# A change to a kernel

A Trainium2 kernel in Tile for eight cores. Each change is traced through the code before it is run; then its result is given, and at the end why.

## The inputs

From the reference program:

~~~python
kernel_name = 'mk_hybrid_d1_jaxref_r4_0cd301'
~~~

The reference program's inputs, by name, type and shape, before any split over the cores:

~~~text
L0_attn_a_x: bfloat16 [8, 512, 256]
L0_attn_a_w_qkv: bfloat16 [768, 256]
L0_attn_a_w_proj: bfloat16 [256, 256]
L0_attn_b_in_proj_weight: bfloat16 [768, 256]
L0_attn_b_in_proj_bias: bfloat16 [768]
L0_attn_b_rel_pos_keys: bfloat16 [33, 256]
L0_attn_b_out_w: bfloat16 [256, 256]
L0_attn_b_out_b: bfloat16 [256]
L0_ffn_Wq: bfloat16 [256, 256]
L0_ffn_bq: bfloat16 [256]
L0_ffn_Wk: bfloat16 [256, 256]
L0_ffn_bk: bfloat16 [256]
L0_ffn_Wv: bfloat16 [256, 256]
L0_ffn_bv: bfloat16 [256]
L0_ffn_Wo: bfloat16 [256, 256]
L0_ffn_bo: bfloat16 [256]
L0_ffn_router_w: bfloat16 [256, 1]
L0_ffn_router_b: bfloat16 [1]
L0_ffn_W1: bfloat16 [4, 256, 1024]
L0_ffn_b1: bfloat16 [4, 1024]
L0_ffn_W2: bfloat16 [4, 1024, 256]
L0_ffn_b2: bfloat16 [4, 256]
L0_ffn_ln1_g: bfloat16 [256]
L0_ffn_ln1_b: bfloat16 [256]
L0_ffn_ln2_g: bfloat16 [256]
L0_ffn_ln2_b: bfloat16 [256]
~~~

## The kernel

This version passes the check below. Lines that stand in the diff are not repeated here, as marked.

~~~python
import concourse.bass as bass
import concourse.tile as tile
from concourse import mybir
F32 = mybir.dt.float32
F16 = mybir.dt.float16
BF = mybir.dt.bfloat16
I32 = mybir.dt.int32
ACTF = mybir.ActivationFunctionType
# ... lines 9 to 15 stand in the diff
    return ap.rearrange("p (h d) -> p h d", d=16)
def flat(ap):
    return ap.rearrange("p a b -> p (a b)")
class Net:
    def __init__(self, tc, ins, outs):
        self.tc, self.nc = tc, tc.nc
        self.ins = {k[3:]: v[tuple(slice(None) for _ in v.shape)] for k, v in ins.items()}
        self.out = outs[0][:, :, :]
    def mm_tile(self, shape, dtype=F32):
        return self.psum.tile(shape, dtype, name="mm", tag="mm", bufs=2)
    def load(self):
        nc, c, ins = self.nc, self.const, self.ins
# ... lines 28 to 34 stand in the diff
        nc.sync.dma_start(out=self.xb[1][:], in_=xin[1])
        nc.scalar.dma_start(out=self.wa_nat[:, 4:6], in_=wsrc[:, 4:6])
        nc.sync.dma_start(out=self.xb[2][:], in_=xin[2])
        nc.sync.dma_start(out=self.xb[3][:], in_=xin[3])
        self.wpa_nat = c.tile([128, 2, 256], BF, name="wpa_nat")
        nc.sync.dma_start(out=self.wpa_nat[:], in_=ins["attn_a_w_proj"].rearrange("(i p) c -> p i c", p=128))
        self.wf_nat = {}
        for n in "qkv":
            t = c.tile([128, 2, 256], BF, name="wf" + n)
            nc.sync.dma_start(out=t[:], in_=ins["ffn_W" + n].rearrange("(i p) o -> p i o", p=128))
            self.wf_nat[n] = t
        ib = ins["attn_b_in_proj_bias"].unsqueeze(0)
        self.brow = c.tile([1, 4, 256], BF, name="brow")
        for k, src in enumerate((ins["ffn_bq"].unsqueeze(0), ins["ffn_bk"].unsqueeze(0), ib[:, 0:256], ib[:, 256:512])):
            nc.sync.dma_start(out=self.brow[:, k, :], in_=src)
        def bc(name, src, n=256):
            t = c.tile([128, n], BF, name=name)
            nc.sync.dma_start(out=t[:], in_=src.partition_broadcast(128))
            return t
        self.bvf = bc("bvf", ins["ffn_bv"])
        self.wof = c.tile([128, 4, 256], BF, name="wof")
        nc.gpsimd.memset(self.wof[:], 0.0)
        src = ins["ffn_Wo"].rearrange("(i j d) o -> j d i o", i=4, j=4, d=16)
        for j in range(4):
            nc.sync.dma_start(out=self.wof[32 * j:32 * j + 16, :, :], in_=src[j])
        nc.sync.dma_start(out=self.wof[16:17, 0, :], in_=ins["ffn_bo"].unsqueeze(0))
        self.g1 = bc("g1", ins["ffn_ln1_g"])
        self.b1n = bc("b1n", ins["ffn_ln1_b"])
        self.rw = bc("rw", ins["ffn_router_w"].rearrange("a b -> (a b)"))
        self.rb = bc("rb", ins["ffn_router_b"], 1)
        self.b1nat = c.tile([32, 128], BF, name="b1nat")
        nc.sync.dma_start(out=self.b1nat[:], in_=ins["ffn_b1"].rearrange("e (f p) -> (e f) p", p=128))
        self.b2row = c.tile([1, 4, 256], BF, name="b2row")
        nc.sync.dma_start(out=self.b2row[:], in_=ins["ffn_b2"].unsqueeze(0))
        self.w1 = c.tile([128, 4, 2, 1024], BF, name="w1")
        self.w2 = c.tile([128, 4, 8, 256], BF, name="w2")
        for e in range(4):
            nc.sync.dma_start(out=self.w1[:, e], in_=ins["ffn_W1"][e].rearrange("(a p) f -> p a f", p=128))
# ... lines 73 to 79 stand in the diff
        self.bvb = bc("bvb", ins["attn_b_in_proj_bias"][512:768])
        self.rel_nat = c.tile([33, 4, 32], BF, name="rel_nat")
        nc.gpsimd.memset(self.rel_nat[:], 0.0)
        for h in range(4):
            nc.sync.dma_start(out=self.rel_nat[:, h, 0:16], in_=ins["attn_b_rel_pos_keys"][:, 0:16])
        self.ob_row_src = ins["attn_b_out_b"].unsqueeze(0)
    def consts(self):
        nc, c = self.nc, self.const
        self.id_bf = c.tile([128, 128], BF, name="id_bf")
        self.id_h = c.tile([128, 128], F16, name="id_h")
        for t in (self.id_bf, self.id_h):
            nc.vector.memset(t[:], 0.0)
            nc.gpsimd.affine_select(out=t[:], in_=t[:], pattern=[[-1, 128]], compare_op=ALU.not_equal, fill=1.0, base=0, channel_multiplier=1)
        self.tri = c.tile([128, 128], BF, name="tri")
        nc.vector.memset(self.tri[:], 1.0)
        nc.gpsimd.affine_select(out=self.tri[:], in_=self.tri[:], pattern=[[1, 128]], compare_op=ALU.is_ge, fill=0.0, base=0, channel_multiplier=-1)
        self.ones_row = c.tile([1, 128], BF, name="ones_row")
        nc.vector.memset(self.ones_row[:], 1.0)
        self.zrow = c.tile([1, 512], BF, name="zrow")
        nc.vector.memset(self.zrow[:], 0.0)
        self.ones_col = c.tile([128, 1], F16, name="ones_col")
        nc.vector.memset(self.ones_col[:], 1.0)
        self.eps = c.tile([128, 1], F32, name="eps")
        nc.vector.memset(self.eps[:], 1e-5)
        self.mhalf = c.tile([128, 1], F32, name="mhalf")
        nc.vector.memset(self.mhalf[:], -0.5)
        self.c512 = c.tile([128, 1], F32, name="c512")
        nc.vector.memset(self.c512[:], 512e-14)
    def transposed(self, nat, i0):
        ps = self.mm_tile([128, 2, 256], BF)
        for a in range(2):
            for i in range(2):
                self.nc.tensor.transpose(ps[:, a, i * 128:(i + 1) * 128], nat[:, i0 + i, a * 128:(a + 1) * 128], self.id_bf[:])
        return ps
    def padded_qk(self, nat, i0, name, copy):
        nc = self.nc
        w = self.const.tile([128, 2, 16, 32], BF, name=name)
        nc.vector.memset(w[:], 0.0)
        ps = self.transposed(nat, i0)
        for a in range(2):
            copy(w[:, a, :, 0:16], heads(ps[:, a]))
        return w
    def plain_v(self, nat, name):
        w = self.const.tile([128, 2, 256], BF, name=name)
        ps = self.transposed(nat, 4)
        self.nc.vector.tensor_copy(w[:], ps[:])
# ... lines 126 to 132 stand in the diff
        wo = c.tile([128, 4, 256], BF, name=name)
        ps = self.mm_tile([128, 4, 256], BF)
        for i in range(4):
            for a in range(2):
                nc.tensor.transpose(ps[:, i, a * 128:(a + 1) * 128], flat(npad[:, a, 4 * i:4 * i + 4, :]), self.id_bf[:])
        nc.vector.tensor_copy(wo[:], ps[:])
        if bias is not None:
            nc.sync.dma_start(out=wo[16:17, 0, :], in_=bias)
        return wo
    def prep_a(self):
        nc = self.nc
        self.wq_a = self.padded_qk(self.wa_nat, 0, "wq_a", nc.vector.tensor_copy)
        self.wk_a = self.padded_qk(self.wa_nat, 2, "wk_a", nc.scalar.copy)
        self.wv_a = self.plain_v(self.wa_nat, "wv_a")
    def prep_ffn(self):
        nc, c = self.nc, self.const
        self.wo_a = self.padded_out_proj(self.wpa_nat, "wo_a", None)
        self.wq_f = c.tile([128, 2, 16, 32], BF, name="wq_f")
        self.wk_f = c.tile([128, 2, 16, 32], BF, name="wk_f")
        for t, n in ((self.wq_f, "q"), (self.wk_f, "k")):
            nc.gpsimd.memset(t[:], 0.0)
# ... lines 154 to 160 stand in the diff
        for w in range(4):
            for i in range(4):
                nc.tensor.matmul(ps[:, w * 4 + i:w * 4 + i + 1], lhsT=flat(bpad[:, w, 4 * i:4 * i + 4, :]), rhs=self.ones_row[:, 0:1], start=True, stop=True)
        self.bcol = c.tile([128, 4, 4], F32, name="bcol")
        nc.vector.tensor_copy(self.bcol[:], ps[:].rearrange("p (w i) -> p w i", i=4))
    def prep_moe(self):
        nc, c = self.nc, self.const
        ps = self.mm_tile([128, 32], BF)
        nc.tensor.transpose(ps[:], self.b1nat[:], self.id_bf[0:32, 0:32])
        b1c = c.tile([128, 4, 8], BF, name="b1c")
        nc.vector.tensor_copy(b1c[:], ps[:].rearrange("p (e f) -> p e f", f=8))
        self.nb1 = c.tile([128, 4, 8], F32, name="nb1")
        nc.vector.tensor_scalar(self.nb1[:], b1c[:], -1.0, None, ALU.mult)
        self.crow = c.tile([1, 4, 256], F16, name="crow")
        for e in range(4):
            ps = self.mm_tile([1, 256])
            for f in range(8):
                nc.tensor.matmul(ps[:], lhsT=b1c[:, e, f:f + 1], rhs=self.w2[:, e, f, :], start=f == 0, stop=f == 7)
            nc.vector.tensor_tensor(self.crow[:, e, :], ps[:], self.b2row[:, e, :], ALU.add)
    def prep_b(self):
        nc, c = self.nc, self.const
        self.wq_b = self.padded_qk(self.wb_nat, 0, "wq_b", nc.vector.tensor_copy)
        self.wk_b = self.padded_qk(self.wb_nat, 2, "wk_b", nc.vector.tensor_copy)
        self.wv_b = self.plain_v(self.wb_nat, "wv_b")
# ... lines 185 to 218 stand in the diff
        mv, r = self.stats(src)
        self.nc.vector.tensor_scalar(dst, src, mv[:, 0:1], r[:], ALU.subtract, ALU.mult)
# ... lines 221 to 229 stand in the diff
        ps = self.mm_tile([128, 2, 128], F16)
        for a in range(2):
# ... lines 232 to 242 stand in the diff
                    nc.tensor.matmul(ps[:, i, :], lhsT=flat(w[:, a, 4 * i:4 * i + 4, :]), rhs=xT[:, a, :], start=a == 0, stop=a == 1)
            if b is None:
                if n == "k":
                    nc.scalar.copy(dst[:], ps[:])
# ... lines 247 to 256 stand in the diff
        if bv is None:
            nc.vector.tensor_copy(va[:, :, 0:16], heads(ps[:]))
# ... lines 259 to 269 stand in the diff
            nc.scalar.activation(l[:], l[:], ACTF.Exp, scale=-1.0)
            nc.vector.tensor_tensor(OT[:], o[:], l[:], ALU.mult)
        else:
            nc.scalar.activation(l[:], ssh[:], ACTF.Ln, scale=1.0 + 512e-8, bias=self.c512[:])
            nc.scalar.activation(l[:], l[:], ACTF.Exp, scale=-1.0)
            nc.vector.scalar_tensor_tensor(ssh[:], ssh[:], 1e-6, vs8[:].unsqueeze(2).to_broadcast([128, 4, 128]), ALU.add, ALU.mult)
# ... lines 276 to 303 stand in the diff
        ps = self.mm_tile([128, 256])
# ... lines 305 to 363 stand in the diff
        nc.vector.tensor_copy(ki[:], key[:])
        nc.vector.tensor_copy(kf[:], ki[:])
        nc.vector.tensor_tensor(up[:], kf[:], key[:], ALU.is_gt)
        nc.vector.tensor_tensor(ki[:], kf[:], up[:], ALU.subtract)
        nc.vector.tensor_single_scalar(ki[:], ki[:], 3, ALU.bitwise_and)
        msk = sm.tile([128, 4], F32, name="msk")
        for e in range(4):
# ... lines 371 to 500 stand in the diff
        tc.sbuf_pool(name="const", bufs=1) as const,
# ... lines 502 to 509 stand in the diff
        net.run()
~~~

## The check

Each version is built for the chip and then run in the instruction-level simulator with its race detector on. The run must end, and the outputs must be finite and agree with the reference within bounds. A version can fail by a data race, a semaphore race, a deadlock, NaN or inf, wrong values, a read of memory that it has not written, or a refusal by the build. The simulator fills memory that was never written with NaN and refuses most reads of bytes that still belong to an earlier tile. Tile gives a tile its slot at its first write; tiles of one tag take their slots in the order in which the code first writes them, while other ready work may be reordered; a deadlock over slots is found when the kernel is built.

## Change 1, to the kernel above

~~~diff
--- before.py
+++ after.py
@@ -9,7 +9,7 @@
 ALU = mybir.AluOpType
 GROUPS = [list(range(8))]
 NT = 4
-BIG = float(2 ** 20)
+SEL = 128.0
 def input_shard_spec():
     return {"L0_attn_a_x": (("core_a", "core_b", "hbm"), None, None)}
 def heads(ap):
@@ -28,7 +28,7 @@
         xin = ins["attn_a_x"][0].rearrange("(i p) f -> i p f", p=128)
         self.x = [c.tile([128, 256], F32, name=f"x{t}") for t in range(NT)]
         self.xb = [c.tile([128, 256], BF, name=f"xb{t}") for t in range(NT)]
-        self.wa_nat = c.tile([128, 6, 256], BF, name="wa_nat")
+        self.wa_nat = c.tile([128, 6, 256], BF, name="wa_nat", tag="w_nat")
         wsrc = ins["attn_a_w_qkv"].rearrange("(i p) c -> p i c", p=128)
         nc.sync.dma_start(out=self.xb[0][:], in_=xin[0])
         nc.scalar.dma_start(out=self.wa_nat[:, 0:4], in_=wsrc[:, 0:4])
@@ -73,7 +73,7 @@
             nc.sync.dma_start(out=self.w2[:, e], in_=ins["ffn_W2"][e].rearrange("(a p) f -> p a f", p=128))
         self.g2 = bc("g2", ins["ffn_ln2_g"])
         self.b2n = bc("b2n", ins["ffn_ln2_b"])
-        self.wb_nat = c.tile([128, 6, 256], BF, name="wb_nat")
+        self.wb_nat = c.tile([128, 6, 256], BF, name="wb_nat", tag="w_nat")
         nc.sync.dma_start(out=self.wb_nat[:], in_=ins["attn_b_in_proj_weight"].rearrange("(i p) c -> p i c", p=128))
         self.wpb_nat = c.tile([128, 2, 256], BF, name="wpb_nat")
         nc.sync.dma_start(out=self.wpb_nat[:], in_=ins["attn_b_out_w"].rearrange("(i p) c -> p i c", p=128))
@@ -126,7 +126,7 @@
         return w
     def padded_out_proj(self, nat, name, bias):
         nc, c = self.nc, self.const
-        npad = c.tile([128, 2, 16, 32], BF, name=name + "_np")
+        npad = c.tile([128, 2, 16, 32], BF, name="npad", tag="npad")
         nc.gpsimd.memset(npad[:], 0.0)
         for a in range(2):
             nc.vector.tensor_copy(npad[:, a, :, 0:16], heads(nat[:, a]))
@@ -154,7 +154,7 @@
             for a in range(2):
                 nc.vector.tensor_copy(t[:, a, :, 0:16], heads(self.wf_nat[n][:, a]))
         self.wv_f = self.wf_nat["v"]
-        bpad = c.tile([1, 4, 16, 32], BF, name="bpad")
+        bpad = self.act.tile([1, 4, 16, 32], BF, name="bpad", tag="every", bufs=2)
         nc.gpsimd.memset(bpad[:], 0.0)
         nc.vector.tensor_copy(bpad[:, :, :, 0:16], self.brow[:].rearrange("p w (h d) -> p w h d", d=16))
         ps = self.mm_tile([128, 16])
@@ -185,34 +185,32 @@
         self.wo_b = self.padded_out_proj(self.wpb_nat, "wo_b", self.ob_row_src)
         ps = self.mm_tile([128, 34], BF)
         nc.tensor.transpose(ps[:, 0:33], self.rel_nat[:].rearrange("r h d -> r (h d)"), self.id_bf[0:33, 0:33])
-        blk = c.tile([128, 4], BF, name="blk")
-        nc.gpsimd.memset(blk[:], 1.0)
-        nc.gpsimd.affine_select(out=blk[:], in_=blk[:], pattern=[[-32, 4]], compare_op=ALU.is_ge, fill=0.0, base=0, channel_multiplier=1)
-        nc.gpsimd.affine_select(out=blk[:], in_=blk[:], pattern=[[32, 4]], compare_op=ALU.is_ge, fill=0.0, base=31, channel_multiplier=-1)
-        self.relb = c.tile([128, 4, 15], BF, name="relb")
-        nc.vector.tensor_tensor(self.relb[:], ps[:, 9:24].unsqueeze(1).to_broadcast([128, 4, 15]), blk[:].unsqueeze(2).to_broadcast([128, 4, 15]), ALU.mult)
-        self.ohf = c.tile([128, 16, 8, 16], BF, name="ohf")
-        nc.gpsimd.memset(self.ohf[:], 0.0)
-        nc.gpsimd.affine_select(out=self.ohf[:], in_=self.ohf[:], pattern=[[-8, 16], [-1, 8], [0, 16]], compare_op=ALU.not_equal, fill=1.0, base=0, channel_multiplier=1)
-        e16 = c.tile([128, 8, 16], BF, name="e16")
-        nc.gpsimd.memset(e16[:], 0.0)
-        nc.gpsimd.affine_select(out=e16[:], in_=e16[:], pattern=[[0, 8], [-1, 16]], compare_op=ALU.not_equal, fill=1.0, base=0, channel_multiplier=1)
-        self.mkr = c.tile([128, 4, 128], BF, name="mkr")
-        ev = e16[:].rearrange("p t n -> p (t n)")
-        for i in range(4):
-            nc.vector.tensor_scalar(self.mkr[:, i, :], ev, -BIG, None, ALU.mult)
-        self.mkl = c.tile([128, 128], BF, name="mkl")
-        nc.vector.memset(self.mkl[:], 0.0)
-        nc.vector.tensor_scalar(self.mkl[0:16, :], ev[0:16, :], -1.0, 1.0, ALU.mult, ALU.add)
+        rT = c.tile([128, 15], F16, name="rT")
+        nc.vector.tensor_copy(rT[:], ps[:, 9:24])
+        self.relk = c.tile([128, 8, 8, 16], F16, name="relk")
+        for t in range(8):
+            nc.gpsimd.tensor_copy(self.relk[:, t], rT[:, 7 - t:15 - t].unsqueeze(2).to_broadcast([128, 8, 16]))
+        sel = c.tile([128, 8, 16], F32, name="sel")
+        nc.gpsimd.memset(sel[:], 0.0)
+        for j in range(4):
+            nc.gpsimd.affine_select(out=sel[:], in_=sel[:], pattern=[[0, 8], [-1, 16]], compare_op=ALU.not_equal, fill=SEL, base=-32 * j - 16, channel_multiplier=1)
+        self.bsel = []
+        for w in (2, 3):
+            t = c.tile([128, 4, 128], F32, name=f"bsel{w}")
+            for i in range(4):
+                nc.vector.tensor_scalar(t[:, i], sel[:].rearrange("p t n -> p (t n)"), self.bcol[:, w, i:i + 1], None, ALU.add)
+            self.bsel.append(t)
+        self.selb = c.tile([128, 1], F32, name="selb")
+        nc.vector.memset(self.selb[:], -0.25 * SEL * SEL)
     def stats(self, src):
         nc = self.nc
         st = self.small.tile([128, 6], F32, name="st")
         mv = self.small.tile([128, 2], F32, name="mv")
-        ve = self.small.tile([128, 1], F32, name="ve")
         r = self.small.tile([128, 1], F32, name="rstd")
         nc.vector.bn_stats(st[:], src)
         nc.vector.bn_aggr(mv[:], st[:])
-        nc.gpsimd.tensor_add(ve[:], mv[:, 1:2], self.eps[:])
+        ve = self.small.tile([128, 1], F32, name="ve")
+        nc.vector.tensor_scalar(ve[:], mv[:, 1:2], 1e-5, None, ALU.add)
         nc.gpsimd.tensor_tensor(r[:], ve[:], self.mhalf[:], ALU.pow)
         return mv, r
     def ln_plain(self, src, dst):
@@ -221,9 +219,8 @@
     def ln_affine(self, src, dst, g, b):
         nc = self.nc
         mv, r = self.stats(src)
-        nc.vector.tensor_scalar(dst, src, mv[:, 0:1], r[:], ALU.subtract, ALU.mult)
-        nc.gpsimd.tensor_mul(dst, dst, g[:])
-        nc.gpsimd.tensor_add(dst, dst, b[:])
+        nc.vector.scalar_tensor_tensor(dst, src, mv[:, 0:1], g[:], ALU.subtract, ALU.mult)
+        nc.vector.scalar_tensor_tensor(dst, dst, r[:], b[:], ALU.mult, ALU.add)
     def to_feature(self, src, name):
         nc = self.nc
         xT = self.act.tile([128, 2, 128], F16, name=name, bufs=3)
@@ -232,11 +229,18 @@
             nc.tensor.transpose(ps[:, a, :], src[:, a * 128:(a + 1) * 128], self.id_h[:])
         nc.vector.tensor_copy(xT[:], ps[:])
         return xT
-    def qkv(self, xT, wq, wk, wv, bq, bk, bv, tag):
+    def new_va(self, tag, n):
+        out = []
+        for t in range(n):
+            va = self.const.tile([128, 16, 32], F16, name=f"va_{tag}{t}")
+            self.nc.gpsimd.memset(va[:, :, 16:32], 1.0)
+            out.append(va)
+        return out
+    def qkv(self, xT, wq, wk, wv, bq, bk, bv, tag, va, bufs):
         nc = self.nc
         outs = []
         for w, b, n in ((wk, bk, "k"), (wq, bq, "q")):
-            dst = self.act.tile([128, 4, 128], F16, name=n + "T", tag=n + tag, bufs=4)
+            dst = self.act.tile([128, 4, 128], F16, name=n + "T", tag=n + tag, bufs=bufs)
             ps = self.mm_tile([128, 4, 128])
             for i in range(4):
                 for a in range(2):
@@ -247,10 +251,8 @@
                 else:
                     nc.vector.tensor_copy(dst[:], ps[:])
             else:
-                nc.vector.tensor_tensor(dst[:], ps[:], b.unsqueeze(2).to_broadcast([128, 4, 128]), ALU.add)
+                nc.vector.tensor_tensor(dst[:], ps[:], b, ALU.add)
             outs.append(dst)
-        va = self.act.tile([128, 16, 32], F16, name="va", tag="v" + tag, bufs=4)
-        nc.gpsimd.memset(va[:], 1.0)
         ps = self.mm_tile([128, 256])
         for a in range(2):
             nc.tensor.matmul(ps[:], lhsT=xT[:, a, :], rhs=wv[:, a, :], start=a == 0, stop=a == 1)
@@ -259,11 +261,14 @@
         else:
             nc.vector.tensor_tensor(va[:, :, 0:16], heads(ps[:]), heads(bv[:]), ALU.add)
         return outs[1], outs[0], va
-    def normalise(self, o, vs8):
+    def normalise(self, o, part, vs8):
         nc = self.nc
         OT = self.act.tile([128, 4, 128], F16, name="OT", bufs=2)
         ssh = self.wk.tile([128, 4, 128], F32, name="ssh")
         l = self.wk.tile([128, 4, 128], F32, name="lnS")
+        if part is not None:
+            nc.vector.tensor_tensor(part[:], part[:], o[:], ALU.add)
+            o = part
         nc.vector.stream_shuffle(ssh[:], o[:], [16] * 32)
         if vs8 is None:
             nc.scalar.activation(l[:], ssh[:], ACTF.Ln)
@@ -276,28 +281,33 @@
             nc.vector.tensor_tensor(ssh[:], o[:], ssh[:], ALU.add)
             nc.vector.tensor_tensor(OT[:], ssh[:], l[:], ALU.mult)
         return OT
-    def attend(self, qT, kTs, vas, diag):
-        nc = self.nc
+    def sums_tile(self):
         o = self.psum.tile([128, 4, 128], F32, name="o", tag="o", bufs=2)
-        nc.tensor.matmul(o[:].rearrange("p i c -> p (i c)"), lhsT=self.zrow[:, 0:128], rhs=self.zrow[:], start=True, stop=False, skip_group_check=True)
-        n = len(kTs)
-        for kt in range(n):
+        first = self.nc.tensor.matmul(o[:, 0, 0:1], lhsT=self.zrow[:, 0:128], rhs=self.zrow[:, 0:1], start=True, stop=True, skip_group_check=True)
+        def gate(mm):
+            self.tc.add_manual_dep(mm.ins, first.ins.name, mybir.DependencyInfo(mybir.DependencyClass.NoSync, mybir.DependencyReason.DATA), reason="bank order")
+        return o, gate
+    def attend(self, qT, kv, diag=None):
+        nc = self.nc
+        o, gate = self.sums_tile()
+        n = len(kv)
+        for kt, (kT, va) in enumerate(kv):
             for jp in range(2):
                 s = self.psum.tile([128, 2, 4, 128], F32, name="s", tag="s", bufs=2)
                 for i in range(4):
                     for h in range(2):
                         j = 2 * jp + h
-                        sl = slice(32 * j, 32 * j + 16)
-                        nc.tensor.matmul(s[:, h, i, :], lhsT=kTs[kt][sl, i, :], rhs=qT[sl, i, :], start=True, stop=True)
+                        sl = slice(32 * j, 32 * j + 32)
+                        gate(nc.tensor.matmul(s[:, h, i, :], lhsT=kT[sl, i, :], rhs=qT[sl, i, :], start=True, stop=True))
                 p = self.pp.tile([128, 2, 4, 128], BF, name="p")
                 nc.scalar.activation(p[:], s[:], ACTF.Exp, scale=0.25)
-                if diag and kt == n - 1:
+                if diag == kt:
                     pv = p[:].rearrange("p h i c -> p (h i) c")
                     nc.vector.tensor_tensor(pv, pv, self.tri[:].unsqueeze(1).to_broadcast([128, 8, 128]), ALU.mult)
                 for i in range(4):
                     for h in range(2):
                         j = 2 * jp + h
-                        nc.tensor.matmul(o[32 * j:32 * j + 32, i, :], lhsT=vas[kt][:, 4 * i + j, :], rhs=p[:, h, i, :], start=False, stop=kt == n - 1, skip_group_check=True)
+                        nc.tensor.matmul(o[32 * j:32 * j + 32, i, :], lhsT=va[:, 4 * i + j, :], rhs=p[:, h, i, :], start=kt == 0, stop=kt == n - 1, skip_group_check=True)
         return o
     def proj_tok(self, OT, wo):
         nc = self.nc
@@ -305,59 +315,169 @@
         for i in range(4):
             nc.tensor.matmul(ps[:], lhsT=OT[:, i, :], rhs=wo[:, i, :], start=i == 0, stop=i == 3)
         return ps
-    def stage_a(self):
-        nc = self.nc
-        q, k, v = [], [], []
+    def stage_a(self, ffn):
+        nc = self.nc
+        q, kv = [], []
+        vas = self.new_va("a", NT)
         for t in range(NT):
             nc.vector.tensor_copy(self.x[t][:], self.xb[t][:])
             xn = self.act.tile([128, 256], F16, name="xn", bufs=3)
             self.ln_plain(self.x[t][:], xn[:])
             xT = self.to_feature(xn, "xT")
-            a, b, c = self.qkv(xT, self.wq_a, self.wk_a, self.wv_a, None, None, None, "a")
-            q.append(a), k.append(b), v.append(c)
+            a, b, c = self.qkv(xT, self.wq_a, self.wk_a, self.wv_a, None, None, None, "a", vas[t], 4)
+            q.append(a), kv.append((b, c))
         vs8 = self.const.tile([128, 4], F32, name="vs8")
         def vsum():
             ps = self.mm_tile([128, 4])
             for i in range(4):
                 for t in range(NT):
-                    nc.tensor.matmul(ps[:, i:i + 1], lhsT=flat(v[t][:, 4 * i:4 * i + 4, :]), rhs=self.ones_col[:], start=t == 0, stop=t == NT - 1)
+                    nc.tensor.matmul(ps[:, i:i + 1], lhsT=flat(vas[t][:, 4 * i:4 * i + 4, :]), rhs=self.ones_col[:], start=t == 0, stop=t == NT - 1)
             nc.vector.tensor_scalar(vs8[:], ps[:], 1e-8, None, ALU.mult)
-        vsum()
         for t in range(NT):
-            o = self.attend(q[t], k[:t + 1], v[:t + 1], True)
+            o = self.attend(q[t], kv[:t + 1], diag=t)
             if t == 0:
+                vsum()
                 self.prep_ffn()
-            OT = self.normalise(o, vs8)
+            OT = self.normalise(o, None, vs8)
             ps = self.proj_tok(OT, self.wo_a)
             nc.vector.tensor_tensor(self.x[t][:], self.x[t][:], ps[:], ALU.add)
-            self.ffn_pre(t)
-    def ffn_start(self):
-        self.fq, self.fk, self.fv, self.src = [], [], [], []
-    def ffn_pre(self, t):
-        nc = self.nc
-        src = self.act.tile([128, 256], F32, name="src", bufs=4)
-        self.ln_plain(self.x[t][:], src[:])
-        srch = self.act.tile([128, 256], F16, name="xn", bufs=3)
+            ffn.pre(t)
+            if t >= 1:
+                ffn.partial(t - 1)
+    def a2a(self, dst, src, stream):
+        with self.tc.collective(replica_groups=GROUPS, shared_outs=[dst[:]], sems=1, stream=stream) as cc:
+            (recv,) = cc.sems
+            inc = cc.remote_dma_broadcast_einops(dst[:], src[:], remote_sem=recv, rearrange="R (S n) f -> S (R n) f")
+            cc.wait_inc(recv, inc, acquire=[dst[:]])
+    def b_send(self, g):
+        snd = self.act.tile([128, 256], F16, name="bsnd", bufs=4)
+        self.ln_plain(self.x[g][:], snd[:])
+        rcv = self.act.tile([128, 256], F16, name="brcv", bufs=4)
+        self.a2a(rcv, snd, "fwd")
+        self.brcv[g] = rcv
+    def b_group(self, g):
+        nc = self.nc
+        xT = self.to_feature(self.brcv[g], "xT")
+        qT, kT, va = self.qkv(xT, self.wq_b, self.wk_b, self.wv_b, self.bsel[0][:], self.bsel[1][:], self.bvb, "b", self.vab[g], 2)
+        o, gate = self.sums_tile()
+        for jp in range(2):
+            s = self.psum.tile([128, 2, 4, 128], F32, name="s", tag="s", bufs=2)
+            for i in range(4):
+                for h in range(2):
+                    j = 2 * jp + h
+                    sl = slice(32 * j, 32 * j + 32)
+                    gate(nc.tensor.matmul(s[:, h, i, :], lhsT=kT[sl, i, :], rhs=qT[sl, i, :], start=True, stop=False, skip_group_check=True))
+            for t in range(8):
+                for h in range(2):
+                    j = 2 * jp + h
+                    sl = slice(32 * j, 32 * j + 16)
+                    c = slice(16 * t, 16 * t + 16)
+                    nc.tensor.matmul(s[:, h, :, c], lhsT=flat(self.relk[sl, t]), rhs=qT[sl, :, c], start=False, stop=True, skip_group_check=True)
+            p = self.pp.tile([128, 2, 4, 128], BF, name="p")
+            nc.scalar.activation(p[:], s[:], ACTF.Exp, scale=0.25, bias=self.selb[:])
+            for i in range(4):
+                for h in range(2):
+                    j = 2 * jp + h
+                    nc.tensor.matmul(o[32 * j:32 * j + 32, i, :], lhsT=va[:, 4 * i + j, :], rhs=p[:, h, i, :], start=True, stop=True, skip_group_check=True)
+        OT = self.normalise(o, None, None)
+        ps = self.proj_tok(OT, self.wo_b)
+        snd = self.act.tile([128, 256], F16, name="csnd", bufs=2)
+        nc.vector.tensor_copy(snd[:], ps[:])
+        rcv = self.act.tile([128, 256], F16, name="crcv", bufs=4)
+        self.a2a(rcv, snd, "ret")
+        nc.vector.tensor_tensor(self.x[g][:], self.x[g][:], rcv[:], ALU.add)
+    def out_send(self, t):
+        nc, tc = self.nc, self.tc
+        mine = self.act.tile([128, 256], BF, name="mine", bufs=4)
+        nc.vector.tensor_copy(mine[:], self.x[t][:])
+        every = self.act.tile([128, 8, 256], BF, name="every", bufs=2)
+        with tc.collective(replica_groups=GROUPS, shared_outs=[every[:]], sems=1, stream="fwd") as cc:
+            (recv,) = cc.sems
+            inc = cc.remote_dma_broadcast_einops(every[:], mine[:], remote_sem=recv, repeat="R p f -> S p R f")
+            cc.wait_inc(recv, inc, acquire=[every[:]])
+        o = self.out.rearrange("r (i p) f -> i p r f", p=128)[t]
+        nc.sync.dma_start(out=o[:, 0:4], in_=every[:, 0:4])
+        nc.scalar.dma_start(out=o[:, 4:8], in_=every[:, 4:8])
+    def run(self):
+        self.nc.scalar.preload_act_table_set("natural_log_exp_and_others")
+        self.load()
+        self.consts()
+        self.prep_a()
+        f1, f2 = Ffn(self, "f"), Ffn(self, "g")
+        self.stage_a(f1)
+        self.prep_moe()
+        self.vab = self.new_va("b", NT)
+        self.prep_b()
+        self.brcv = {}
+        f2.new_va()
+        f1.partial(NT - 2)
+        def later(t):
+            self.b_group(t)
+            f2.pre(t)
+            if len(f2.order) < NT:
+                f2.partial(len(f2.order) - 1)
+        f1.rest(self.b_send, later)
+        f2.rest(self.out_send, lambda t: None)
+class Ffn:
+    def __init__(self, net, tag):
+        self.n, self.tag = net, tag
+        self.order, self.q, self.kv, self.src, self.part = [], {}, {}, {}, {}
+        self.vas = None
+    def new_va(self):
+        if self.vas is None:
+            self.vas = self.n.new_va(self.tag, NT)
+    def pre(self, t):
+        n, nc = self.n, self.n.nc
+        self.new_va()
+        src = n.act.tile([128, 256], F32, name="src", bufs=8)
+        n.ln_plain(n.x[t][:], src[:])
+        srch = n.act.tile([128, 256], F16, name="xn", bufs=3)
         nc.gpsimd.tensor_copy(srch[:], src[:])
-        xT = self.to_feature(srch, "xT")
-        a, b, c = self.qkv(xT, self.wq_f, self.wk_f, self.wv_f, self.bcol[:, 0], self.bcol[:, 1], self.bvf, "f")
-        self.fq.append(a), self.fk.append(b), self.fv.append(c), self.src.append(src)
-    def ffn_post(self, t, o):
-        nc = self.nc
-        OT = self.normalise(o, None)
-        ps = self.proj_tok(OT, self.wof)
+        xT = n.to_feature(srch, "xT")
+        bc = [n.bcol[:, w].unsqueeze(2).to_broadcast([128, 4, 128]) for w in range(2)]
+        a, b, c = n.qkv(xT, n.wq_f, n.wk_f, n.wv_f, bc[0], bc[1], n.bvf, "f", self.vas[t], 8)
+        self.q[t], self.kv[t], self.src[t] = a, (b, c), src
+        self.order.append(t)
+    def partial(self, idx):
+        n, nc = self.n, self.n.nc
+        t = self.order[idx]
+        o = n.attend(self.q[t], [self.kv[k] for k in self.order[:idx + 1]])
+        part = n.act.tile([128, 4, 128], F32, name="part", bufs=3)
+        nc.vector.tensor_copy(part[:], o[:])
+        self.part[t] = part
+    def rest(self, tail, later):
+        n = self.n
+        seq = [(self.order[i], self.order[i + 1:]) for i in range(NT - 2, -1, -1)] + [(self.order[-1], self.order)]
+        pend, done = None, None
+        for t, ks in seq:
+            o = n.attend(self.q[t], [self.kv[k] for k in ks])
+            if pend is not None:
+                self.moe(*pend)
+                tail(pend[0])
+                if done is not None:
+                    later(done)
+                done = pend[0]
+            pend = (t,) + self.post(t, o)
+        self.moe(*pend)
+        tail(pend[0])
+        later(done)
+        later(pend[0])
+    def post(self, t, o):
+        n, nc = self.n, self.n.nc
+        OT = n.normalise(o, self.part.get(t), None)
+        ps = n.proj_tok(OT, n.wof)
         r1 = self.src[t]
         nc.vector.tensor_tensor(r1[:], r1[:], ps[:], ALU.add)
-        xm = self.act.tile([128, 256], F32, name="xm", bufs=3)
-        self.ln_affine(r1[:], xm[:], self.g1, self.b1n)
-        xmh = self.act.tile([128, 256], F16, name="xn", bufs=3)
+        xm = n.act.tile([128, 256], F32, name="xm", bufs=3)
+        n.ln_affine(r1[:], xm[:], n.g1, n.b1n)
+        xmh = n.act.tile([128, 256], F16, name="xn", bufs=3)
         nc.vector.tensor_copy(xmh[:], xm[:])
-        xmT = self.to_feature(xmh, "xmT")
-        sm = self.small
+        xmT = n.to_feature(xmh, "xmT")
+        sm = n.small
         key = sm.tile([128, 1], F32, name="key")
-        junk = self.wk.tile([128, 256], F32, name="junk")
-        nc.vector.tensor_tensor_reduce(junk[:], xm[:], self.rw[:], 1.0, 0.0, ALU.mult, ALU.add, accum_out=key[:])
-        nc.vector.tensor_scalar(key[:], key[:], self.rb[:, 0:1], None, ALU.add)
+        junk = n.wk.tile([128, 256], F32, name="junk")
+        nc.vector.tensor_tensor_reduce(junk[:], xm[:], n.rw[:], 1.0, 0.0, ALU.mult, ALU.add, accum_out=key[:])
+        nc.vector.tensor_scalar(key[:], key[:], n.rb[:, 0:1], None, ALU.add)
         ki = sm.tile([128, 1], I32, name="ki")
         kf = sm.tile([128, 1], F32, name="kf")
         up = sm.tile([128, 1], F32, name="up")
@@ -371,130 +491,24 @@
             nc.vector.tensor_scalar(msk[:, e:e + 1], ki[:], float(e), None, ALU.is_equal)
         return xm, xmT, msk
     def moe(self, t, xm, xmT, msk):
-        nc = self.nc
+        n, nc = self.n, self.n.nc
         for e in range(4):
-            h = self.hp.tile([128, 8, 128], F16, name="h")
+            h = n.hp.tile([128, 8, 128], F16, name="h")
             for fh in range(2):
-                ps = self.mm_tile([128, 4, 128])
+                ps = n.mm_tile([128, 4, 128])
                 for f4 in range(4):
                     f = fh * 4 + f4
                     for a in range(2):
-                        nc.tensor.matmul(ps[:, f4, :], lhsT=self.w1[:, e, a, f * 128:(f + 1) * 128], rhs=xmT[:, a, :], start=a == 0, stop=a == 1)
-                nc.vector.tensor_tensor(h[:, fh * 4:fh * 4 + 4, :], ps[:], self.nb1[:, e, fh * 4:fh * 4 + 4].unsqueeze(2).to_broadcast([128, 4, 128]), ALU.max)
-            ps = self.mm_tile([128, 256])
-            nc.tensor.matmul(ps[:], lhsT=self.ones_row[:], rhs=self.crow[:, e, :], start=True, stop=False)
+                        nc.tensor.matmul(ps[:, f4, :], lhsT=n.w1[:, e, a, f * 128:(f + 1) * 128], rhs=xmT[:, a, :], start=a == 0, stop=a == 1)
+                nc.vector.tensor_tensor(h[:, fh * 4:fh * 4 + 4, :], ps[:], n.nb1[:, e, fh * 4:fh * 4 + 4].unsqueeze(2).to_broadcast([128, 4, 128]), ALU.max)
+            ps = n.mm_tile([128, 256])
+            nc.tensor.matmul(ps[:], lhsT=n.ones_row[:], rhs=n.crow[:, e, :], start=True, stop=False)
             for f in range(8):
-                nc.tensor.matmul(ps[:], lhsT=h[:, f, :], rhs=self.w2[:, e, f, :], start=False, stop=f == 7)
+                nc.tensor.matmul(ps[:], lhsT=h[:, f, :], rhs=n.w2[:, e, f, :], start=False, stop=f == 7)
             nc.vector.scalar_tensor_tensor(xm[:], ps[:], msk[:, e:e + 1], xm[:], ALU.mult, ALU.add)
-        y = self.act.tile([128, 256], F32, name="y", bufs=2)
-        self.ln_affine(xm[:], y[:], self.g2, self.b2n)
-        nc.gpsimd.tensor_add(self.x[t][:], self.x[t][:], y[:])
-    def ffn(self, tail, extra):
-        pend = None
-        fk, fv, fq = self.fk, self.fv, self.fq
-        for t in range(NT):
-            o = self.attend(fq[t], fk, fv, False)
-            if pend is not None:
-                self.moe(*pend)
-                tail(pend[0])
-                extra(pend[0])
-            pend = (t,) + self.ffn_post(t, o)
-        self.moe(*pend)
-        tail(pend[0])
-        extra(pend[0])
-    def a2a(self, dst, src, stream):
-        with self.tc.collective(replica_groups=GROUPS, shared_outs=[dst[:]], sems=1, stream=stream) as cc:
-            (recv,) = cc.sems
-            inc = cc.remote_dma_broadcast_einops(dst[:], src[:], remote_sem=recv, rearrange="R (S n) f -> S (R n) f")
-            cc.wait_inc(recv, inc, acquire=[dst[:]])
-    def b_send(self, g):
-        snd = self.act.tile([128, 256], F16, name="bsnd", bufs=4)
-        self.ln_plain(self.x[g][:], snd[:])
-        rcv = self.act.tile([128, 256], F16, name="brcv", bufs=4)
-        self.a2a(rcv, snd, "fwd")
-        self.brcv.append(rcv)
-    def b_group(self, g):
-        nc = self.nc
-        xT = self.to_feature(self.brcv[g], "xT")
-        qT, kT, va = self.qkv(xT, self.wq_b, self.wk_b, self.wv_b, self.bcol[:, 2], self.bcol[:, 3], self.bvb, "b")
-        ps = self.mm_tile([128, 16, 15])
-        for i in range(4):
-            nc.tensor.matmul(ps[:, 4 * i:4 * i + 4, :], lhsT=qT[:, i, :], rhs=self.relb[:], start=True, stop=True)
-        rel = self.wk.tile([128, 16, 15], F16, name="rel")
-        nc.vector.tensor_copy(rel[:], ps[:])
-        ps = self.mm_tile([128, 128])
-        for t in range(8):
-            w = self.wk.tile([128, 16, 8], F16, name="relw", bufs=3)
-            nc.gpsimd.tensor_copy(w[:], rel[:, :, 7 - t:15 - t])
-            nc.tensor.matmul(ps[:, t * 16:(t + 1) * 16], lhsT=flat(w[:]), rhs=self.id_h[:, t * 16:(t + 1) * 16], start=True, stop=True)
-        c = self.wk.tile([128, 128], F16, name="crel")
-        nc.vector.tensor_copy(c[:], ps[:])
-        o = self.psum.tile([128, 4, 128], F32, name="o", tag="o", bufs=2)
-        for jp in range(2):
-            s = self.psum.tile([128, 2, 4, 128], F32, name="s", tag="s", bufs=2)
-            for h in range(2):
-                nc.tensor.matmul(s[:, h].rearrange("p i c -> p (i c)"), lhsT=self.mkl[:], rhs=self.mkr[:].rearrange("p i c -> p (i c)"), start=True, stop=False, skip_group_check=True)
-            for i in range(4):
-                for h in range(2):
-                    nc.tensor.matmul(s[:, h, i, :], lhsT=self.ohf[:, 4 * i + 2 * jp + h].rearrange("p s n -> p (s n)"), rhs=c[:], start=False, stop=False, skip_group_check=True)
-            for i in range(4):
-                for h in range(2):
-                    j = 2 * jp + h
-                    sl = slice(32 * j, 32 * j + 16)
-                    nc.tensor.matmul(s[:, h, i, :], lhsT=kT[sl, i, :], rhs=qT[sl, i, :], start=False, stop=True, skip_group_check=True)
-            p = self.pp.tile([128, 2, 4, 128], BF, name="p")
-            nc.scalar.activation(p[:], s[:], ACTF.Exp, scale=0.25)
-            for i in range(4):
-                for h in range(2):
-                    j = 2 * jp + h
-                    nc.tensor.matmul(o[32 * j:32 * j + 32, i, :], lhsT=va[:, 4 * i + j, :], rhs=p[:, h, i, :], start=True, stop=True)
-        OT = self.normalise(o, None)
-        ps = self.proj_tok(OT, self.wo_b)
-        snd = self.act.tile([128, 256], F16, name="csnd", bufs=2)
-        nc.vector.tensor_copy(snd[:], ps[:])
-        rcv = self.act.tile([128, 256], F16, name="crcv", bufs=4)
-        self.a2a(rcv, snd, "ret")
-        nc.gpsimd.tensor_add(self.x[g][:], self.x[g][:], rcv[:])
-        self.ffn_pre(g)
-    def out_send(self, t):
-        nc, tc = self.nc, self.tc
-        mine = self.act.tile([128, 256], BF, name="mine", bufs=4)
-        nc.vector.tensor_copy(mine[:], self.x[t][:])
-        every = self.act.tile([128, 8, 256], BF, name="every", bufs=4)
-        with tc.collective(replica_groups=GROUPS, shared_outs=[every[:]], sems=1, stream="fwd") as cc:
-            (recv,) = cc.sems
-            inc = cc.remote_dma_broadcast_einops(every[:], mine[:], remote_sem=recv, repeat="R p f -> S p R f")
-            cc.wait_inc(recv, inc, acquire=[every[:]])
-        o = self.out.rearrange("r (i p) f -> i p r f", p=128)[t]
-        nc.sync.dma_start(out=o[:, 0:4], in_=every[:, 0:4])
-        nc.scalar.dma_start(out=o[:, 4:8], in_=every[:, 4:8])
-    def run(self):
-        nop = lambda t: None
-        self.nc.scalar.preload_act_table_set("natural_log_exp_and_others")
-        self.load()
-        self.consts()
-        self.prep_a()
-        self.ffn_start()
-        self.stage_a()
-        self.prep_moe()
-        self.prep_b()
-        self.brcv = []
-        queue = []
-        fk, fv, fq, src = self.fk, self.fv, self.fq, self.src
-        def extra(t):
-            if t >= 1:
-                self.with_lists(lambda: self.b_group(t - 1))
-            if t == NT - 1:
-                self.with_lists(lambda: self.b_group(t))
-        self.next_lists = ([], [], [], [])
-        self.ffn(self.b_send, extra)
-        self.fq, self.fk, self.fv, self.src = self.next_lists
-        self.ffn(self.out_send, nop)
-    def with_lists(self, f):
-        keep = (self.fq, self.fk, self.fv, self.src)
-        self.fq, self.fk, self.fv, self.src = self.next_lists
-        f()
-        self.fq, self.fk, self.fv, self.src = keep
+        y = n.act.tile([128, 256], F32, name="y", bufs=2)
+        n.ln_affine(xm[:], y[:], n.g2, n.b2n)
+        nc.vector.tensor_tensor(n.x[t][:], n.x[t][:], y[:], ALU.add)
 def kernel(tc, ins, outs):
     net = Net(tc, ins, outs)
     with (
@@ -502,8 +516,8 @@
         tc.sbuf_pool(name="act", bufs=1) as act,
         tc.sbuf_pool(name="small", bufs=6) as small,
         tc.sbuf_pool(name="wk", bufs=2) as wk,
-        tc.sbuf_pool(name="pp", bufs=3) as pp,
-        tc.sbuf_pool(name="hp", bufs=2) as hp,
+        tc.sbuf_pool(name="pp", bufs=6) as pp,
+        tc.sbuf_pool(name="hp", bufs=3) as hp,
         tc.psum_pool(name="psum", bufs=1) as psum,
     ):
         net.const, net.act, net.small, net.wk, net.pp, net.hp, net.psum = const, act, small, wk, pp, hp, psum
~~~

### Trace

Step 1. The hunks in order.
- `BIG` becomes `SEL = 128.0`.
- `wa_nat` and `wb_nat` share const tag `w_nat` (one slot); both `npad` tiles share one slot; `bpad` moves to act tag `every`, now `bufs=2`.
- `prep_b`: `blk`, `relb`, `ohf`, `mkr` and `mkl` go; `rT`, `relk`, `sel`, `bsel` and `selb` come.
- `stats` and `ln_affine` move arithmetic to the vector engine.
- `new_va` makes constant V tiles whose ones fill only columns 16:32.
- `qkv` takes `va` and `bufs`; `normalise` takes `part`.
- `sums_tile` replaces the whole-bank zero matmul by one column and adds a `gate`.
- `attend` uses 32 contraction rows and `start=kt == 0`.
- `b_group` builds its scores as `start=True, stop=False`, then `start=False` rel matmuls.
- `Ffn` splits attention into `partial` and `rest`; `run` is rewritten; `pp` and `hp` grow.

Step 2. Can `w_nat` block? `load` writes `wb_nat` on the sync queue before `prep_a` reads `wa_nat`. The second write needs `wa_nat` released by the transposes in `prep_a`. Those need `id_bf`, an `mm` slot and `wa_nat`, whose DMAs precede `wb_nat`. Nothing behind `wb_nat` on sync feeds them, so there is no cycle.

Step 3. `npad`: `wo_a` transposes its tile before `wo_b` writes the next. `bpad` is 4*16*32*2 = 4096 bytes and `every` is 8*256*2 = 4096, so sizes match. Order on the tag is bpad, every0..every3; every2 needs an earlier tile of the tag released. Output t's DMAs do not depend on a later `every`. The body of the collective's readiness exchange is not printed; nothing printed makes a cycle.

Step 4. Are the relative indices right? The old index was 7-t+s, by `rel[:, :, 7 - t:15 - t]`. The new `relk[:, t]` is `rT[:, 7 - t:15 - t]` spread over n, so key (s,n') gets 7-t+s again. At t=0 the slice is 7:15 and at t=7 it is 0:8, both within 15. Partition 32h+d of `rT` matches `qT[32*j:32*j+16]`. `[16,128]` against `[16,4,16]` gives `s[:, h, :, c]` as `[128,4,16]`. The indices hold.

Step 5. Is the selector right? `p - n - 32*j - 16 == 0` puts 128 on row 32j+16+n. `bcol` is zero on rows 16..31, since `bpad` is zeroed and only 0:16 are copied. With 32 rows, q·k gains 16384 when the n values match, and `selb` removes 0.25*16384 = 4096. An fp32 step near 16384 is 2^-9, about 0.0005 after scaling. A wrong n gets about -4096 and exp gives 0. For a and f, rows 16..31 are zero through the padded weights and bias. The arithmetic is sound only if the q·k term survives in PSUM.

Step 6. Does it survive? `s` is `[128,2,4,128]` F32, so each h is 4*128*4 = 2048 bytes, one bank. Lines: `matmul(s[:, h, i, :], ..., start=True, stop=False, skip_group_check=True)`, then `matmul(s[:, h, :, c], lhsT=flat(self.relk[sl, t]), ..., start=False, stop=True, ...)`. The Trainium skill's PSUM page says a first-matmul flag clears the written bits of the whole 2 KiB bank on the written quadrants; a matmul without it adds where the bit is set and overwrites where clear.
- Bank h=0, i=0: all bits cleared, columns 0..127 set.
- i=1: the bank cleared again, columns 128..255 set.
- i=3: cleared again, only columns 384..511 set.
- rel t=0, c=0:16: blocks i=0,1,2 have clear bits and are overwritten by the rel product; i=3 adds. t=4 and t=7 do the same on c=64:80 and 112:128.
Any issue order of the four starts leaves only the last block's bits. The gate fixes nothing here, for it is on the `o` bank.

Step 7. The consequence. For three of the four i, s holds only rel·q, without the 16384. `activation(p, s, Exp, scale=0.25, bias=selb)` is exp(small - 4096) = 0 for every key. Then `o` is 0 in those blocks, the row of sums (partition 32j+16, shuffled by `[16] * 32`) included. `normalise(o, None, None)` takes Ln(0) = -inf, Exp with scale -1 gives inf, and `o * l` is 0*inf = NaN. It enters `proj_tok`, which sums over i, so every token of the group becomes NaN.

Step 8. `attend` has the same pattern. In quadrant j at kt=0, `start=kt == 0` fires for i=0,1,2,3, so only i=3 keeps its bits. At kt=1 with `start=False`, blocks i=0..2 are overwritten and the kt=0 sum is lost. Stage a, t=0 has n=1 and is right; at t=1 three blocks keep only kt=1, and at t=3 only kt=3. Those sums are positive (at least the diagonal), so stage a is finite but wrong. The old code's one `start=True` over the whole bank followed by `start=False` did not have this.

Step 9. The parts. In `stage_a`, t=1,2,3 call partial(0), (1), (2); `run` then calls `f1.partial(NT - 2)`, partial(2) again. That is four `part` tiles on three slots. The third, replaced in the dict, is accessed only by its own copy, so its slot frees and the fourth can take it from the free pool. Under a strictly rotating policy the fourth would wait on part 0, which `rest` reads only later; the printed lines do not show one. In `f1.rest`, posts release order 2,1,0 before each of f2's three parts.

Step 10. Other places. `order` for f2 is [2,1,0,3], and `pre` fills q, kv and src before each `partial`. `kf`/`qf` with 8 buffers and `src` with 8 hold both networks. `va` is fully covered by 0:16 and 16:32. `ln_affine` computes (x-m)*g, then *r+b, in place element for element. `part + o` has one PSUM input. `bcol` is written in `prep_ffn`, before `prep_b`.

Step 11. Weighing. Steps 6 and 8 hold on every schedule. Stage a's loss is finite and shows only in a final comparison; the loss in `b_group` makes inf and then NaN during the run. A slot deadlock at `part` is a lesser possibility. The forecast is non-finite values, first from `normalise` in `b_group`, provided the simulator clears the bits per bank as the chip does.

Verdict before the run: it produces NaN or inf (chance of passing: 23 in 100).

### Result

The version produced NaN or inf.

~~~text
concourse.bass_interp.WorkerFailure: Worker process crashed during simulation: 1 (exit code 1), 2 (exit code 1), 3 (exit code 1), 4 (exit code 1), 5 (exit code 1), 6 (exit code 1), 7 (exit code 1), 8 (exit code 1)
Worker 1 raised bass_rust.NonfiniteError: dt.float32@ssh_2365_set:[[512, 128], [1, 512]]_acted has 49152 nonfinite elements, 75%
(The other workers' errors are in this exception's `raised`, and on stderr.)
~~~

## Trying a fix

Steps 6 and 7 found this: `ssh` holds 128*512 = 65536 elements, and 49152 are three of four `i` blocks, whose zero sums give Ln = -inf. Each bank needs one clearing start, ordered first. Step 8's same slip in `attend` is mended too.

~~~diff
--- before.py
+++ after.py
@@ -308,5 +308,5 @@
                     for h in range(2):
                         j = 2 * jp + h
-                        nc.tensor.matmul(o[32 * j:32 * j + 32, i, :], lhsT=va[:, 4 * i + j, :], rhs=p[:, h, i, :], start=kt == 0, stop=kt == n - 1, skip_group_check=True)
+                        nc.tensor.matmul(o[32 * j:32 * j + 32, i, :], lhsT=va[:, 4 * i + j, :], rhs=p[:, h, i, :], start=False, stop=kt == n - 1, skip_group_check=True)
         return o
     def proj_tok(self, OT, wo):
@@ -361,4 +361,5 @@
         qT, kT, va = self.qkv(xT, self.wq_b, self.wk_b, self.wv_b, self.bsel[0][:], self.bsel[1][:], self.bvb, "b", self.vab[g], 2)
         o, gate = self.sums_tile()
+        lead = {}
         for jp in range(2):
             s = self.psum.tile([128, 2, 4, 128], F32, name="s", tag="s", bufs=2)
@@ -367,5 +368,10 @@
                     j = 2 * jp + h
                     sl = slice(32 * j, 32 * j + 32)
-                    gate(nc.tensor.matmul(s[:, h, i, :], lhsT=kT[sl, i, :], rhs=qT[sl, i, :], start=True, stop=False, skip_group_check=True))
+                    mm = nc.tensor.matmul(s[:, h, i, :], lhsT=kT[sl, i, :], rhs=qT[sl, i, :], start=i == 0, stop=False, skip_group_check=True)
+                    gate(mm)
+                    if i == 0:
+                        lead[h] = mm
+                    else:
+                        self.tc.add_manual_dep(mm.ins, lead[h].ins.name, mybir.DependencyInfo(mybir.DependencyClass.NoSync, mybir.DependencyReason.DATA), reason="bank order")
             for t in range(8):
                 for h in range(2):
~~~

In `b_group` only `i == 0`, which is written first, clears a bank, and the rel products then add in all four blocks. In `attend` the column matmul of `sums_tile` clears the bank and `gate` orders it before every sum. The build already passed, so a slot deadlock is unlikely. The risks are a wrong value that the NaN hid and the new edges; a pass is more likely than not. Chance of passing: 77 in 100.

The patched version passed the check.

The run confirms that the reported failure of change 1 is gone and that the check finds no second fault behind it; the patched version was not run on a chip. The patch cures the fault. The `attend` hunk was not run alone. The `start=True` sums in `b_group` are harmless, since each block gets a single matmul.

## Why change 1 failed

The deciding rule is the Trainium skill's PSUM page: a start clears the written bits of the whole bank on the quadrants that it writes, not only those of its own columns. Before the change, one whole-bank `start=True` matmul, on `mkl` in `b_group` and on `zrow` in `attend`, came ahead of `start=False` matmuls only in its bank.

The chip would be harmed too: the page measures the same clearing on trn2, with wrong numbers and no error (not run).

The trace in hindsight. The cause was right; steps 6 and 7 decided it. One statement is false. Step 8: "three blocks keep only kt=1, and at t=3 only kt=3". The first half holds for t=1, but at t=3 kt=1 overwrites and sets the bits, so kt=2 and kt=3 add: only kt=0 is lost, and the blocks hold kt=1+2+3. The fault in step 8 stands, and the patched version lacks it, with `start=False` behind the opening matmul of `sums_tile`. Step 9's slot doubt is settled: a deadlock over slots is found when the kernel is built, and this version was built and ran. Step 3 rested on the unprinted readiness exchange; step 11's proviso about the simulator is met by the 75%.

To carry over. When a matmul group opened once per bank is split into several `start=True` matmuls on column blocks of that bank, followed by `start=False` matmuls, list, for each 32-partition quadrant, which columns still have their written bits after the last start there.
